# A change to a kernel

A Trainium2 kernel in raw Bass. Each change is traced through the code before it is run; then its result is given, and at the end why.

## The inputs

From the reference program:

~~~python
kernel_name = 'mk_sandwich_d1_jaxref_r4_e4b3e1'
~~~

The reference program's inputs, by name, type and shape:

~~~text
L0_attn_x: float32 [8, 512, 256]
L0_attn_W_qkv: float32 [768, 256]
L0_attn_W_o: float32 [256, 256]
L0_attn_W_LTM: float32 [16, 16, 16]
L0_attn_V_gs: float32 [16]
L0_attn_V_T0: float32 [16]
L0_attn_beta_tau: float32 [16]
L0_attn_beta_gm: float32 [16]
L0_attn_C_ch: float32 [16]
L0_attn_gamma: float32 [16]
L0_attn_alpha_ppd: float32 [1]
L0_attn_IC_threshold: float32 [1]
L0_ffn_W_fc: float32 [1024, 256]
L0_ffn_W_proj: float32 [256, 1024]
~~~

## The kernel

This version passes the check below. Parts that the changes do not touch are left out, as marked.

~~~python
from contextlib import ExitStack
import numpy as np
import concourse.bass as bass
from concourse import mybir
F32 = mybir.dt.float32
F32R = mybir.dt.float32r
ALU = mybir.AluOpType
ACT = mybir.ActivationFunctionType
AX = mybir.AxisListType
B, L, D, H, DK, F = 8, 512, 256, 16, 16, 1024
P = 128
KT = D // P
HALVES = KT
HH = H // HALVES
TILES = L // P
FT = F // P
# ... lines 17 to 24 stand in the diff
    mem, spikes = np.float32(0), 0
    for _ in range(STEPS):
        reset = np.float32(mem - np.float32(THRESHOLD) > 0)
        mem = np.float32(np.float32(BETA) * mem + y) - reset * np.float32(THRESHOLD)
        spikes += int(mem - np.float32(THRESHOLD) > 0)
    return spikes
def spike_drives():
    out = []
    for k in range(1, STEPS + 1):
        low, high = np.float32(0), np.float32(2)
        while np.nextafter(low, high, dtype=np.float32) < high:
            mid = np.float32((low + high) / 2)
            low, high = (mid, high) if spike_count(mid) < k else (low, mid)
        out.append(float(low))
    return out
DRIVES = spike_drives()
def step_features(s):
    j = s % HS
    first = j // 2 + 8 * (j % 2)
    return s // HS, (first, first + 4)
def build(nc, x, w_qkv, w_o, w_fc, w_proj, w_ltm, head_params, shared_params, ident, head_mask, pick, out):
    ctx = ExitStack()
    with ctx:
        def sb(name, shape, dt=F32):
            return ctx.enter_context(nc.sbuf_tensor(name, shape, dt))
        def ps(name, shape):
            return ctx.enter_context(nc.psum_tensor(name, shape, F32))
        def sem(name):
# ... lines 53 to 60 stand in the diff
        mean_sb = sb("mean_sb", [P, HH])
        wt = sb("wt", [P, HALVES * DK])
        hp = sb("hp", [P, 6, HALVES])
        shp = sb("shp", [P, 2])
        vn = sb("vn", [P, HALVES * DK])
        absv, zt, goc, marg, signm, sp_v, t0, t1, t2 = (
            sb(name, [P, HALVES * DK]) for name in "absv zt goc marg signm sp_v t0 t1 t2".split())
        gvt = sb("gvt", [P, HALVES])
        rch = sb("rch", [P, HALVES])
        ret = sb("ret", [P, HALVES * DK])
        coef = sb("coef", [P, HALVES * DK])
        wblk = sb("wblk", [P, HALVES, DK, HH])
        summer = sb("summer", [P, HALVES, 4, GRP, 4 * HH])
        eps_sb = sb("eps_sb", [P, 2])
        ksum = sb("ksum", [P, KT, H])
        stats = [sb(f"stats{i}", [P, TILES, 6]) for i in range(4)]
        moments = [sb(f"moments{i}", [P, 3, TILES]) for i in range(4)]
        dev = [sb(f"dev{i}", [P, TILES]) for i in range(4)]
# ... lines 79 to 84 stand in the diff
        kdev = sb("kdev", [P, TILES * HH])
        krd = sb("krd", [P, TILES * HH])
        krx = sb("krx", [P, TILES * HH, DK])
        kf = sb("kf", [P, HALVES, L])
        qf = sb("qf", [P, HALVES, L])
        vf = sb("vf", [P, L])
        vh = sb("vh", [P, HALVES, L], F32R)
        vl = sb("vl", [P, HALVES, L], F32R)
        hebb = sb("hebb", [P, 2, 2, L])
        state = sb("state", [P, NS, 2, L])
        prod = sb("prod", [P, NZ, 2, L])
        yt = sb("yt", [P, HALVES, L])
# ... lines 97 to 127 stand in the diff
        def run(eng, iteration):
            iteration(0, True, False, False, True)
            iteration(1, True, True, False, True)
# ... lines 131 to 135 left out
        def tokens(u):
            return slice(u * P, (u + 1) * P)
        def by_tile(a, b):
            return a[bass.ds(b * L, L), :].rearrange("(u p) d -> p u d", p=P)
        PASSES = ((0, 0), (0, 1), (1, 0))
        block = ctx.enter_context(nc.Block())
        @block.sync
        def _(sp):
            sp.dma_start(xa[:, :, :], by_tile(x, 0)).then_inc(S["x_in"], 16)
            sp.dma_start(ident_sb[:, :], ident).then_inc(S["tables_in"], 16)
            sp.dma_start(wqkv_raw, w_qkv.rearrange("(t p) n -> p t n", p=P)).then_inc(S["tables_in"], 16)
            sp.dma_start(mask_sb[:, :], head_mask).then_inc(S["tables_in"], 16)
            sp.dma_start(wt[:, :], w_ltm).then_inc(S["params_in"], 16)
            sp.dma_start(hp[:, :, :], head_params).then_inc(S["params_in"], 16)
# ... lines 150 to 156 stand in the diff
                    sp.dma_start(xa[:, :, :], by_tile(x, g + 1)).then_inc(S["x_in"], 16)
                if two_before:
                    sp.wait_ge(S["res_done"], at(g - 1))
                    sp.dma_start(by_tile(out, g - 2), x1k[:, :, :]).then_inc(S["out_done"], 16)
                if before:
                    if not two_before: sp.wait_ge(S["x1_done"], at(g))
                    sp.wait_ge(S["out_done"], at(16 * (g - 1)))
                    sp.dma_start(x1k[:, :, :], x1[:, :, :]).then_inc(S["keep_done"], 16)
                if now:
                    if not two_before: sp.wait_ge(S["n3_done"], at(TILES * g))
                    sp.wait_ge(S["keep_done"], at(16 * g))
                    sp.dma_start(x1[:, :, :], by_tile(x, g)).then_inc(S["again_in"], 16)
            run(sp, iteration)
            sp.wait_ge(S["out_done"], at(16 * B))
        @block.tensor
# ... lines 172 to 178 stand in the diff
                last.then_inc(S["xt_turned"], 1)
            def project(b, first_col, done):
                for t in range(KT):
                    for i, j in PASSES:
                        last = pe.matmul(p_a[:, :], wqkv_s[:, i, t, first_col:first_col + P], xt[:, j, t, :],
                                         start=(t == i == j == 0), stop=(t == KT - 1 and i == 1))
                last.then_inc(S[done], 1)
            def project_k(b, half):
                pe.wait_ge(S["xt_low"], at(KT * (b + 1)))
                pe.wait_ge(S["k_done"], at(2 * b + half))
                project(b, D + half * P, "k_proj")
            def project_v(b, half):
                pe.wait_ge(S["k_dev"], at(2 * b + half + 1))
                project(b, 2 * D + half * P, "v_proj")
            def project_q(b, half):
                pe.wait_ge(S["v_done"], at(2 * b + half + 1))
                project(b, half * P, "q_proj")
            def key_variance(b, half):
                pe.wait_ge(S["k_sq"], at(2 * b + half + 1))
                for u in range(TILES):
                    last = pe.matmul(p_a[:, u * HH:(u + 1) * HH], ksq[:, u * P:(u + 1) * P], mean_sb[:, :],
                                     start=True, stop=True)
                last.then_inc(S["k_var"], 1)
            def key_scale(b, half):
                pe.wait_ge(S["k_spread"], at(2 * b + half + 1))
                pe.wait_ge(S["q_done"], at(2 * b + half + 1))
                for u in range(TILES):
                    scale = krx[:, u * HH:(u + 1) * HH, :].rearrange("p h e -> p (h e)")
                    last = pe.transpose(p_a[:, tokens(u)], scale, ident_sb[:, :])
                last.then_inc(S["k_scale"], 1)
            def replicate(b, s):
                half, features = step_features(s)
                pe.wait_ge(S["hebb_done"], at(SLOTS * b + s - 1))
                if s % HS == 0:
                    pe.wait_ge(S["v_low"], at(2 * b + half + 1))
                for i, d in enumerate(features):
                    pe.matmul(p_rep[s % 2][:, i, :], pick_sb[:, d, :], vh[:, half, :], start=True, stop=False)
                    last = pe.matmul(p_rep[s % 2][:, i, :], pick_sb[:, d, :], vl[:, half, :], start=False, stop=True)
                last.then_inc(S["rep_done"], 1)
# ... lines 218 to 271 stand in the diff
            turn_x(0, 0)
            turn_x(0, 1)
            pe.wait_ge(S["qkv_low"], 1)
            project_k(0, 0)
            key_variance(0, 0)
            project_v(0, 0)
            project_q(0, 0)
            key_scale(0, 0)
            pe.wait_ge(S["weights_in"], 48)
# ... lines 281 to 322 stand in the diff
            act.wait_ge(S["setup_ready"], 1)
            nc.scalar.activation(zt[:, :], absv[:, :], ACT.Exp, scale=-1.0).then_inc(S["setup_exp"], 1)
            act.wait_ge(S["setup_ready"], 2)
            nc.scalar.activation(ret[:, :], goc[:, :], ACT.Exp, scale=-1.0)
            nc.scalar.activation(signm[:, :], marg[:, :], ACT.Tanh).then_inc(S["setup_exp"], 1)
            def deviation(n, b):
                act.wait_ge(S[f"n{n}_var"], at(b + 1))
                eps = eps_sb[:, 1:2] if n == 4 else eps_sb[:, 0:1]
                nc.scalar.activation(dev[n - 1][:, :], moments[n - 1][:, 2, :], ACT.Sqrt, bias=eps,
                                     scale=1.0 / D).then_inc(S[f"n{n}_dev"], 1)
            def norm(n, b, src, dst, used, count):
                act.wait_ge(S[f"n{n}_step"], at(2 * (b + 1)))
                act.wait_ge(S[used], at(count))
                for u in range(TILES):
                    nc.scalar.activation(dst[:, u, :], src[:, u, :], ACT.Identity, scale=rdev[n - 1][:, u:u + 1],
                                         bias=nmr[n - 1][:, u:u + 1]).then_inc(S[f"n{n}_done"], 1)
            def copy(src, dst, ready, count, done):
                act.wait_ge(S[ready], at(count))
# ... lines 341 to 349 stand in the diff
                nc.scalar.copy(kc[:, :], p_a[:, :])
                nc.scalar.activation(ksq[:, :], p_a[:, :], ACT.Square).then_inc(S["k_sq"], 1)
            def key_deviation(b, half):
                act.wait_ge(S["k_var"], at(2 * b + half + 1))
                nc.scalar.activation(kdev[:, :], p_a[:, 0:TILES * HH], ACT.Sqrt, bias=eps_sb[:, 0:1]).then_inc(
                    S["k_dev"], 1)
            def copy_v(b, half):
                act.wait_ge(S["v_low"], at(2 * b + half))
                copy(p_a[:, :], vf[:, :], "v_proj", 2 * b + half + 1, "v_done")
                copy(vf[:, :], vh[:, half, :], "v_done", 2 * b + half + 1, "v_high")
            def copy_q(b, half):
                act.wait_ge(S["prod_done"], at(SLOTS * (b - 1) + HS * (half + 1)))
# ... lines 362 to 431 stand in the diff
            v = nc.vector
            steps = [0]
            def step(ins):
# ... lines 435 to 437 left out
            def statistics(n, b, src, ready, count):
                dve.wait_ge(S[ready], at(count))
                dve.wait_ge(S[f"n{n}_var"], at(b))
                for u in range(TILES):
                    last = v.bn_stats(stats[n - 1][:, u, :], src[:, u, :])
                last.then_inc(S[f"n{n}_stats"], 1)
# ... lines 444 to 447 left out
                v.tensor_tensor(mo[:, 1, :], st[:, :, 1], st[:, :, 4], ALU.subtract).then_inc(S[f"n{n}_diff"], 1)
                v.tensor_tensor(mo[:, 2, :], st[:, :, 2], st[:, :, 5], ALU.add).then_inc(S[f"n{n}_diff"], 1)
                dve.wait_ge(S[f"n{n}_diff"], at(3 * b + 1))
                v.scalar_tensor_tensor(mo[:, 1, :], mo[:, 1, :], D / 4, mo[:, 1, :], ALU.mult, ALU.mult).then_inc(
# ... lines 452 to 454 left out
            def scales(n, b):
                dve.wait_ge(S[f"n{n}_dev"], at(b + 1))
                dve.wait_ge(S[f"n{n}_done"], at(TILES * b))
                v.reciprocal(rdev[n - 1][:, :], dev[n - 1][:, :]).then_inc(S[f"n{n}_step"], 1)
                dve.wait_ge(S[f"n{n}_step"], at(2 * b + 1))
                v.scalar_tensor_tensor(nmr[n - 1][:, :], moments[n - 1][:, 0, :], -0.5, rdev[n - 1][:, :], ALU.mult,
                                       ALU.mult).then_inc(S[f"n{n}_step"], 1)
            def key_reciprocal(b, half):
                dve.wait_ge(S["k_dev"], at(2 * b + half + 1))
                v.reciprocal(krd[:, :], kdev[:, :]).then_inc(S["k_rdev"], 1)
                dve.wait_ge(S["k_rdev"], at(2 * b + half + 1))
                v.tensor_copy(krx[:, :, :], krd[:, :].unsqueeze(2).broadcast_to([P, TILES * HH, DK])).then_inc(
                    S["k_spread"], 1)
            def norm_k(b, half):
# ... lines 469 to 483 stand in the diff
                if s % HS == 0:
                    dve.wait_ge(S["k_done"], at(2 * b + s // HS + 1))
                key = kf[:, s // HS, :].unsqueeze(1).broadcast_to([P, 2, L])
                v.tensor_tensor(hebb[:, s % 2, :, :], p_rep[s % 2][:, :, :], key, ALU.mult).then_inc(
                    S["hebb_done"], 1)
            def states(b, s):
                half, features = step_features(s)
                dve.wait_ge(S["hebb_done"], at(SLOTS * b + s + 1))
                dve.wait_ge(S["prod_done"], at(SLOTS * b + s + 1 - NS))
                for i, d in enumerate(features):
# ... lines 494 to 508 stand in the diff
            step(v.memset(summer[:, :, :, :, :], 0.0))
            statistics(1, 0, xa, "x_in", 16)
            dve.wait_ge(S["params_in"], 48)
            step(v.tensor_tensor(gvt[:, :], hp[:, 0, :], hp[:, 1, :], ALU.subtract))
            for half in range(HALVES):
                hs = slice(half * DK, (half + 1) * DK)
                last = v.tensor_scalar(vn[:, hs], wt[:, hs], gvt[:, half:half + 1], None, ALU.add)
            step(last)
# ... lines 517 to 530 left out
            for half in range(HALVES):
# ... lines 532 to 534 left out
                last = v.tensor_scalar(marg[:, hs], t0[:, hs], shp[:, 1:2], shp[:, 0:1], ALU.subtract, ALU.mult)
            last.then_inc(S["setup_ready"], 1)
            scales(1, 0)
            dve.wait_ge(S["tables_in"], 48)
            kw = wqkv_raw[:, :, D:2 * D].rearrange("p t (h e) -> p t h e", e=DK)
            v.tensor_scalar(mean_sb[:, :], mask_sb[:, :], 1.0 / DK, None, ALU.mult)
            for t in range(KT):
                last = v.tensor_reduce(ksum[:, t, :], kw[:, t, :, :], AX.X, ALU.add)
            step(last)
            step(v.tensor_scalar(ksum[:, :, :], ksum[:, :, :], 1.0 / DK, None, ALU.mult))
            for t in range(KT):
                v.tensor_tensor(kw[:, t, :, :], kw[:, t, :, :], ksum[:, t, :].unsqueeze(2).broadcast_to([P, H, DK]),
                                ALU.subtract).then_inc(S["centred"], 1)
            dve.wait_ge(S["qkv_high"], 1)
            v.tensor_tensor(wqkv_s[:, 1, :, :], wqkv_raw, wqkv_s[:, 0, :, :].bitcast(F32), ALU.subtract).then_inc(
                S["qkv_low"], 1)
# ... lines 551 to 554 left out
            for half in range(HALVES):
                hs = slice(half * DK, (half + 1) * DK)
                step(v.scalar_tensor_tensor(t0[:, hs], sp_v[:, hs], hp[:, 3, half:half + 1], t1[:, hs], ALU.mult,
                                            ALU.mult))
            dve.wait_ge(S["setup_exp"], 2)
            for half in range(HALVES):
# ... lines 561 to 569 stand in the diff
                hs = slice(half * DK, (half + 1) * DK)
                v.tensor_tensor(wblk[:, half, :, :], mask.broadcast_to([P, DK, HH]),
                                wt[:, hs].unsqueeze(2).broadcast_to([P, DK, HH]), ALU.mult)
                for dl in range(4):
                    by_group = coef[:, hs].rearrange("p (g l) -> p g l", g=GRP)[:, :, dl]
                    last = v.tensor_tensor(summer[:, half, dl, :, dl * HH:(dl + 1) * HH],
                                           mask.broadcast_to([P, GRP, HH]),
                                           by_group.unsqueeze(2).broadcast_to([P, GRP, HH]), ALU.mult)
            last.then_inc(S["tables_done"], 1)
            dve.wait_ge(S["tables_done"], 1)
# ... lines 580 to 608 stand in the diff
            p = nc.gpsimd
            def read(b, s):
                pool.wait_ge(S["state_done"], at(2 * (SLOTS * b + s + 1)))
                pool.wait_ge(S["sum_done"], at(HS * b + s // 2 - 1))
                if s % HS == 0:
                    pool.wait_ge(S["q_done"], at(2 * b + s // HS + 1))
                p.tensor_tensor(prod[:, s % NZ, :, :], state[:, s % NS, :, :],
                                qf[:, s // HS, :].unsqueeze(1).broadcast_to([P, 2, L]), ALU.mult).then_inc(
                    S["prod_done"], 1)
            def add_attention(b):
                pool.wait_ge(S["n2_done"], at(TILES * (b + 1)))
                pool.wait_ge(S["again_in"], at(16 * (b + 1)))
                p.tensor_tensor(x1[:, :, :], x1[:, :, :], oo[:, :, :], ALU.add).then_inc(S["x1_done"], 1)
            def add_feed_forward(b):
# ... lines 623 to 647 stand in the diff
    head_of = np.arange(P) // DK
    head_mask = (head_of[:, None] == np.arange(HH)[None, :]).astype(np.float32)
    pick = np.zeros((P, DK, P), np.float32)
    for d in range(DK):
        pick[d * HH + head_of, d, np.arange(P)] = 1.0
    return ident, head_mask, pick
def kernel(**inputs):
# ... lines 655 to 658 left out
    def by_value_feature(w):
        return w.reshape(HALVES, HH, DK, -1).transpose(0, 2, 1, 3).reshape(D, -1)
    w_qkv = a["L0_attn_W_qkv"]
    w_qkv = np.concatenate([w_qkv[:2 * D], by_value_feature(w_qkv[2 * D:])]).T
    w_o = by_value_feature(a["L0_attn_W_o"].T)
    w_ltm = a["L0_attn_W_LTM"].reshape(HALVES, HH, DK, DK).transpose(1, 3, 0, 2).reshape(P, HALVES * DK)
    names = ["V_gs", "V_T0", "beta_tau", "beta_gm", "C_ch", "gamma"]
    by_head = np.stack([a["L0_attn_" + n].reshape(HALVES, HH).T for n in names], 1)
    head_params = np.repeat(by_head, DK, 0)
    shared = np.broadcast_to(np.concatenate([a["L0_attn_alpha_ppd"], a["L0_attn_IC_threshold"]])[None], (P, 2))
    ident, head_mask, pick = constants()
# ... lines 670 to 676 left out
    for name, value in given.items():
        value = np.ascontiguousarray(value)
# ... lines 679 to 685 left out
~~~

## The check

Each version is built for the chip and then run in the instruction-level simulator with its race detector on. The run must end, and the outputs must be finite and agree with the reference within bounds. A version can fail by a data race, a semaphore race, a deadlock, NaN or inf, wrong values, a read of memory that it has not written, or a refusal by the build. The simulator fills memory that was never written with NaN and refuses most reads of bytes that still belong to an earlier tile. The race detector takes semaphore waits and drains, with what follows from them, as order. Queue order serves between TensorE's matmuls and transposes, except in the row-tile case below; on another engine it does not order a compute instruction's write after an earlier compute instruction's read, whatever the distance. It also counts as data races, when nothing orders them, two engines on one PSUM bank and 32-partition quadrant, reads included; two matmuls from different row tiles of one tiling mode into one bank and quadrant; and two Pool instructions in which different Q7 cores both read or both write the same 16 partitions, the cores being counted from each operand's start partition. A wait on an engine's compute instruction covers its earlier compute instructions. Most reads of SBUF or PSUM bytes last written under another tensor's name are refused, padding included.

## Change 1, to the kernel above

~~~diff
--- before.py
+++ after.py
@@ -17,8 +17,8 @@
 GRP = 4
 SLOTS = 16
 HS = SLOTS // HALVES
-NS = 2
-NZ = 4
+NS = 4
+NZ = 8
 LN_EPS = 1e-5
 STEPS, BETA, THRESHOLD = 5, 0.9, 1.0
 def spike_count(y):
@@ -53,8 +53,8 @@
             return ctx.enter_context(nc.semaphore(name))
         wqkv_s = sb("wqkv_s", [P, 2, KT, 3 * D], F32R)
         wfc_s = sb("wfc_s", [P, 2, KT, F], F32R)
-        wproj_s = sb("wproj_s", [P, 2, FT, D], F32R)
         wo_sb = sb("wo_sb", [P, HALVES, D])
+        wproj_sb = sb("wproj_sb", [P, FT, D])
         pick_sb = sb("pick_sb", [P, DK, P], F32R)
         ident_sb = sb("ident_sb", [P, P])
         mask_sb = sb("mask_sb", [P, HH])
@@ -79,6 +79,7 @@
         rdev = [sb(f"rdev{i}", [P, TILES]) for i in range(4)]
         nmr = [sb(f"nmr{i}", [P, TILES]) for i in range(4)]
         xa = sb("xa", [P, TILES, D])
+        xf = sb("xf", [P, KT, L])
         xt = sb("xt", [P, 2, KT, L], F32R)
         kc = sb("kc", [P, L])
         ksq = sb("ksq", [P, L])
@@ -97,31 +98,30 @@
         oo = sb("oo", [P, TILES, D])
         x1 = sb("x1", [P, TILES, D])
         x1k = sb("x1k", [P, TILES, D])
+        x1f = sb("x1f", [P, KT, L])
         x1t = sb("x1t", [P, 2, KT, L], F32R)
         hr = sb("hr", [P, 2, L])
-        hf = sb("hf", [P, 2, L])
-        ht = sb("ht", [P, 2, FT, L], F32R)
+        ht = sb("ht", [P, FT, L])
         yf = sb("yf", [P, TILES, D])
         spk = sb("spk", [P, TILES, D])
         raw = prod[:, :, :, :].rearrange("p z i l -> p (z i l)")
         wfc_raw = raw[:, 0:KT * F].rearrange("p (t n) -> p t n", t=KT)
-        wproj_raw = raw[:, KT * F:KT * F + FT * D].rearrange("p (f n) -> p f n", f=FT)
         wqkv_raw = hebb[:, :, :, :].rearrange("p z i l -> p (z i l)")[:, 0:KT * 3 * D].rearrange(
             "p (t n) -> p t n", t=KT)
         p_rep = [ps(f"p_rep{i}", [P, 2, L]) for i in range(2)]
-        p_y = [ps(f"p_y{i}", [P, L]) for i in range(HALVES)]
+        p_y = ps("p_y", [P, L])
         p_a = ps("p_a", [P, L])
-        p_c = ps("p_c", [P, L])
+        p_c = [ps(f"p_c{i}", [P, L]) for i in range(2)]
         S = {name: sem(name) for name in """
             x_in params_in tables_in weights_in again_in out_done keep_done
             setup_ready setup_exp centred qkv_high qkv_low wide_high wide_low tables_done setup_step
-            n1_stats n1_diff n1_var n1_dev n1_step n1_done  xt_turned xt_high xt_low
+            n1_stats n1_diff n1_var n1_dev n1_step n1_done  xt_turned xt_done xt_high xt_low
             k_proj k_sq k_var k_dev k_rdev k_spread k_scale k_done  v_proj v_done  q_proj q_done
             pick_in v_high v_low
             rep_done hebb_done state_done prod_done sum_done y_done
             o_proj o_done n2_stats n2_diff n2_var n2_dev n2_step n2_done x1_done
-            n3_stats n3_diff n3_var n3_dev n3_step n3_done  x1_turned x1t_high x1t_low
-            up_done relu_done h_done h_high h_low down_done yf_done
+            n3_stats n3_diff n3_var n3_dev n3_step n3_done  x1_turned x1t_done x1t_high x1t_low
+            up_done relu_done h_done down_done yf_done
             spike_step n4_stats n4_diff n4_var n4_dev n4_step n4_done res_done""".split()}
         def at(value):
             return max(value, 0) if isinstance(value, int) else value
@@ -150,7 +150,7 @@
             sp.dma_start(shp[:, :], shared_params).then_inc(S["params_in"], 16)
             sp.dma_start(wo_sb[:, :, :], w_o.rearrange("(t p) n -> p t n", p=P)).then_inc(S["weights_in"], 16)
             sp.dma_start(wfc_raw, w_fc.rearrange("(t p) n -> p t n", p=P)).then_inc(S["weights_in"], 16)
-            sp.dma_start(wproj_raw, w_proj.rearrange("(t p) n -> p t n", p=P)).then_inc(S["weights_in"], 16)
+            sp.dma_start(wproj_sb[:, :, :], w_proj.rearrange("(t p) n -> p t n", p=P)).then_inc(S["weights_in"], 16)
             def iteration(g, now, before, two_before, after):
                 if after:
                     sp.wait_ge(S["xt_turned"], at(KT * (g + 1)))
@@ -172,7 +172,7 @@
         def _(pe):
             def turn_x(b, t):
                 pe.wait_ge(S["k_done"], at(2 * b))
-                pe.wait_ge(S["xt_low"], at(KT * b + t))
+                pe.wait_ge(S["xt_done"], at(KT * b + t))
                 pe.wait_ge(S["n1_done"], at(TILES * (b + 1)))
                 for u in range(TILES):
                     last = pe.transpose(p_a[:, tokens(u)], xa[:, u, t * P:(t + 1) * P], ident_sb[:, :])
@@ -218,54 +218,52 @@
             def sums(b, m):
                 half, dl = m // 4, m % 4
                 if dl == 0:
-                    pe.wait_ge(S["y_done"], at(2 * (b - 1) + half + 1))
+                    pe.wait_ge(S["y_done"], at(2 * b + half))
                     pe.wait_ge(S["q_done"], at(2 * b + half + 1))
-                    pe.matmul(p_y[half][:, :], wblk[:, half, :, :].rearrange("p d h -> p (d h)"), qf[:, half, :],
+                    pe.matmul(p_y[:, :], wblk[:, half, :, :].rearrange("p d h -> p (d h)"), qf[:, half, :],
                               start=True, stop=False, skip_group_check=True)
                 pe.wait_ge(S["prod_done"], at(SLOTS * b + 2 * m + 2))
                 for grp in range(GRP):
                     s = 2 * m + grp // 2
-                    last = pe.matmul(p_y[half][32 * grp:32 * grp + 32, :], summer[:, half, dl, grp, :],
+                    last = pe.matmul(p_y[32 * grp:32 * grp + 32, :], summer[:, half, dl, grp, :],
                                      prod[:, s % NZ, grp % 2, :], start=False, stop=(dl == 3),
                                      skip_group_check=True)
                 last.then_inc(S["sum_done"], 1)
             def project_out(b, t):
                 pe.wait_ge(S["relu_done"], at(FT * b))
-                pe.wait_ge(S["yf_done"], at(TILES * (b - 1) + 2))
-                pe.wait_ge(S["o_done"], at(2 * b + t))
+                pe.wait_ge(S["yf_done"], at(TILES * b))
                 pe.wait_ge(S["y_done"], at(2 * (b + 1)))
                 for i in range(2):
                     for half in range(HALVES):
-                        last = pe.matmul(p_c[:, i * D:(i + 1) * D], yt[:, half, tokens(2 * t + i)], wo_sb[:, half, :],
-                                         start=(half == 0), stop=(half == HALVES - 1))
+                        last = pe.matmul(p_c[(t + 1) % 2][:, i * D:(i + 1) * D], yt[:, half, tokens(2 * t + i)],
+                                         wo_sb[:, half, :], start=(half == 0), stop=(half == HALVES - 1))
                 last.then_inc(S["o_proj"], 1)
             def turn_x1(b, t):
+                pe.wait_ge(S["n3_done"], at(TILES * (b + 1)))
                 pe.wait_ge(S["o_done"], at(2 * (b + 1)))
-                pe.wait_ge(S["yf_done"], at(TILES * b))
-                pe.wait_ge(S["x1t_low"], at(KT * b + t))
-                pe.wait_ge(S["n3_done"], at(TILES * (b + 1)))
+                pe.wait_ge(S["yf_done"], at(TILES * (b - 1) + 2 + t))
                 for u in range(TILES):
-                    last = pe.transpose(p_c[:, tokens(u)], oo[:, u, t * P:(t + 1) * P], ident_sb[:, :])
+                    last = pe.transpose(p_c[t][:, tokens(u)], oo[:, u, t * P:(t + 1) * P], ident_sb[:, :])
                 last.then_inc(S["x1_turned"], 1)
             def up(b, f):
                 pe.wait_ge(S["x1t_low"], at(KT * (b + 1)))
-                pe.wait_ge(S["relu_done"], at(FT * b + f))
+                pe.wait_ge(S["relu_done"], at(FT * b + f - 1))
+                if f == 1: pe.wait_ge(S["yf_done"], at(TILES * b))
                 for t in range(KT):
                     for i, j in PASSES:
-                        last = pe.matmul(p_c[:, :], wfc_s[:, i, t, f * P:(f + 1) * P], x1t[:, j, t, :],
+                        last = pe.matmul(p_c[(f + 1) % 2][:, :], wfc_s[:, i, t, f * P:(f + 1) * P], x1t[:, j, t, :],
                                          start=(t == i == j == 0), stop=(t == KT - 1 and i == 1))
                 last.then_inc(S["up_done"], 1)
             def down(b, u, part, next_too):
+                bank = p_c[(u + 1) % 2]
                 if part == 0:
-                    pe.wait_ge(S["h_low"], at(FT * (b + 1)))
-                    pe.wait_ge(S["relu_done"], at(FT * (b + 1)))
-                    pe.wait_ge(S["yf_done"], at(TILES * b + u))
-                    if next_too and u >= 2:
-                        pe.wait_ge(S["o_done"], at(2 * (b + 2)))
+                    pe.wait_ge(S["h_done"], at(FT * (b + 1)))
+                    if u >= 2: pe.wait_ge(S["yf_done"], at(TILES * b + u - 1))
+                    if next_too and u < 2: pe.wait_ge(S["o_done"], at(2 * (b + 1) + u + 1))
+                    if next_too and u == 3: pe.wait_ge(S["x1t_done"], at(KT * (b + 1) + 1))
                 for f in range(part * FT // 2, (part + 1) * FT // 2):
-                    for i, j in PASSES:
-                        last = pe.matmul(p_c[:, 0:D], ht[:, i, f, tokens(u)], wproj_s[:, j, f, :],
-                                         start=(f == i == j == 0), stop=(f == FT - 1 and i == 1))
+                    last = pe.matmul(bank[:, 0:D], ht[:, f, tokens(u)], wproj_sb[:, f, :],
+                                     start=(f == 0), stop=(f == FT - 1))
                 if part == 1:
                     last.then_inc(S["down_done"], 1)
             pe.wait_ge(S["tables_in"], 48)
@@ -281,42 +279,44 @@
             pe.wait_ge(S["pick_in"], 16)
             replicate(0, 0)
             pe.wait_ge(S["tables_done"], 1)
-            pe.wait_ge(S["wide_low"], 2)
+            pe.wait_ge(S["wide_low"], 1)
             def iteration(g, now, before, two_before, after):
+                b, b1, b2 = g + 1, g - 1, g - 2
                 for s in range(SLOTS):
                     if now and s < SLOTS - 1: replicate(g, s + 1)
+                    if before and s in (0, 2): sums(b1, 6 + s // 2)
+                    if now and s >= 4 and s % 2 == 0: sums(g, (s - 4) // 2)
                     if now:
-                        if s == 0: project_k(g, 1)
-                        if s == 1: key_variance(g, 1)
-                        if s == 2: project_v(g, 1)
-                        if s == 3: project_q(g, 1)
-                        if s == 4: key_scale(g, 1)
+                        if s == 1: project_k(g, 1)
+                        if s == 2: key_variance(g, 1)
+                        if s == 3: project_v(g, 1)
+                        if s == 5: project_q(g, 1)
+                        if s == 6: key_scale(g, 1)
+                    if after:
+                        if s == 6: turn_x(b, 0)
+                        if s == 7: turn_x(b, 1)
+                        if s == 9: project_k(b, 0)
+                        if s == 10: key_variance(b, 0)
+                        if s == 11: project_v(b, 0)
+                        if s == 13: project_q(b, 0)
+                        if s == 14: key_scale(b, 0)
                     if two_before:
-                        if s < 3: up(g - 2, 5 + s)
-                        if s == 3:
-                            down(g - 2, 0, 0, before)
-                            down(g - 2, 0, 1, before)
-                        if 4 <= s < 6: down(g - 2, 1, s - 4, before)
-                    if before and s == 5:
-                        project_out(g - 1, 0)
-                        project_out(g - 1, 1)
-                    if two_before and 6 <= s < 10: down(g - 2, s // 2 - 1, s % 2, before)
-                    if after:
-                        if s == 6:
-                            turn_x(g + 1, 0)
-                            turn_x(g + 1, 1)
-                        if s == 7: project_k(g + 1, 0)
-                        if s == 8: key_variance(g + 1, 0)
-                        if s == 9: project_v(g + 1, 0)
-                        if s == 10: project_q(g + 1, 0)
-                        if s == 12: key_scale(g + 1, 0)
+                        if s == 0:
+                            up(b2, 3)
+                            up(b2, 4)
+                        if 1 <= s < 4: up(b2, 4 + s)
+                        if 5 <= s < 11: down(b2, (s - 5) // 2, (s - 5) % 2, before)
+                    if before and s == 4:
+                        project_out(b1, 0)
+                        project_out(b1, 1)
                     if before and s == 11:
-                        turn_x1(g - 1, 0)
-                        turn_x1(g - 1, 1)
-                    if before and s >= 11: up(g - 1, s - 11)
-                    if before and s in (0, 2): sums(g - 1, 6 + s // 2)
-                    if now and s >= 4 and s % 2 == 0: sums(g, (s - 4) // 2)
-                    if after and s == SLOTS - 1: replicate(g + 1, 0)
+                        turn_x1(b1, 0)
+                        turn_x1(b1, 1)
+                    if two_before and s == 12:
+                        down(b2, 3, 0, before)
+                        down(b2, 3, 1, before)
+                    if before and s >= 13: up(b1, s - 13)
+                    if after and s == SLOTS - 1: replicate(b, 0)
             run(pe, iteration)
         @block.scalar
         def _(act):
@@ -341,9 +341,10 @@
                 nc.scalar.copy(dst, src).then_inc(S[done], 1)
             def norm1(b):
                 norm(1, b, xa, xa, "x_in", 16 * (b + 1))
-            def copy_xt(b):
-                for t in range(KT):
-                    copy(p_a[:, :], xt[:, 0, t, :], "xt_turned", KT * b + t + 1, "xt_high")
+            def copy_xt(b, t):
+                act.wait_ge(S["xt_low"], at(KT * (b - 1) + t + 1))
+                copy(p_a[:, :], xf[:, t, :], "xt_turned", KT * b + t + 1, "xt_done")
+                copy(xf[:, t, :], xt[:, 0, t, :], "xt_done", KT * b + t + 1, "xt_high")
             def square_k(b, half):
                 act.wait_ge(S["k_proj"], at(2 * b + half + 1))
                 act.wait_ge(S["k_done"], at(2 * b + half))
@@ -362,70 +363,73 @@
                 copy(p_a[:, :], qf[:, half, :], "q_proj", 2 * b + half + 1, "q_done")
             def copy_y(b, half):
                 act.wait_ge(S["o_proj"], at(2 * b))
-                copy(p_y[half][:, :], yt[:, half, :], "sum_done", HS * b + 4 * (half + 1), "y_done")
+                copy(p_y[:, :], yt[:, half, :], "sum_done", HS * b + 4 * (half + 1), "y_done")
             def copy_o(b, t):
                 act.wait_ge(S["x1_turned"], at(KT * b))
-                copy(p_c[:, :], oo[:, 2 * t:2 * t + 2, :].rearrange("p u d -> p (u d)"), "o_proj", 2 * b + t + 1,
+                copy(p_c[(t + 1) % 2][:, :], oo[:, 2 * t:2 * t + 2, :].rearrange("p u d -> p (u d)"), "o_proj", 2 * b + t + 1,
                      "o_done")
-            def copy_x1t(b):
-                for t in range(KT):
-                    copy(p_c[:, :], x1t[:, 0, t, :], "x1_turned", KT * b + t + 1, "x1t_high")
+            def copy_x1t(b, t):
+                act.wait_ge(S["x1t_low"], at(KT * (b - 1) + t + 1))
+                copy(p_c[t][:, :], x1f[:, t, :], "x1_turned", KT * b + t + 1, "x1t_done")
+                copy(x1f[:, t, :], x1t[:, 0, t, :], "x1t_done", KT * b + t + 1, "x1t_high")
             def hidden(b, f):
                 act.wait_ge(S["up_done"], at(FT * b + f + 1))
                 act.wait_ge(S["h_done"], at(FT * b + f - 1))
-                act.wait_ge(S["h_low"], at(FT * b + f - 1))
-                nc.scalar.activation(hr[:, f % 2, :], p_c[:, :], ACT.Relu).then_inc(S["relu_done"], 1)
+                nc.scalar.activation(hr[:, f % 2, :], p_c[(f + 1) % 2][:, :], ACT.Relu).then_inc(S["relu_done"], 1)
                 act.wait_ge(S["relu_done"], at(FT * b + f + 1))
-                nc.scalar.activation(hf[:, f % 2, :], hr[:, f % 2, :], ACT.Square).then_inc(S["h_done"], 1)
-                copy(hf[:, f % 2, :], ht[:, 0, f, :], "h_done", FT * b + f + 1, "h_high")
+                nc.scalar.activation(ht[:, f, :], hr[:, f % 2, :], ACT.Square).then_inc(S["h_done"], 1)
             def copy_yf(b, u):
-                act.wait_ge(S["spike_step"], at(STEPS * b))
-                copy(p_c[:, 0:D], yf[:, u, :], "down_done", TILES * b + u + 1, "yf_done")
+                act.wait_ge(S["n4_step"], at(2 * b))
+                copy(p_c[(u + 1) % 2][:, 0:D], yf[:, u, :], "down_done", TILES * b + u + 1, "yf_done")
             deviation(1, 0)
             norm1(0)
             act.wait_ge(S["centred"], KT)
             nc.scalar.copy(wqkv_s[:, 0, :, :], wqkv_raw).then_inc(S["qkv_high"], 1)
-            copy_xt(0)
+            copy_xt(0, 0)
+            copy_xt(0, 1)
             square_k(0, 0)
             key_deviation(0, 0)
             copy_v(0, 0)
             copy_q(0, 0)
             act.wait_ge(S["weights_in"], 48)
             nc.scalar.copy(wfc_s[:, 0, :, :], wfc_raw).then_inc(S["wide_high"], 1)
-            nc.scalar.copy(wproj_s[:, 0, :, :], wproj_raw).then_inc(S["wide_high"], 1)
             def iteration(g, now, before, two_before, after):
                 b, b1, b2 = g + 1, g - 1, g - 2
                 for s in range(SLOTS):
-                    if two_before and s < 3: hidden(b2, 5 + s)
+                    if before and s == 3: copy_y(b1, 1)
+                    if two_before:
+                        if s == 0: hidden(b2, 3)
+                        if s < 4: hidden(b2, 4 + s)
                     if now:
-                        if s == 0: square_k(g, 1)
-                        if s == 1: key_deviation(g, 1)
-                        if s == 2: copy_v(g, 1)
-                        if s == 3: copy_q(g, 1)
-                    if after and s == 3: deviation(1, b)
-                    if two_before and s == 3: copy_yf(b2, 0)
-                    if before and s == 3: copy_y(b1, 1)
-                    if two_before and s == 5: copy_yf(b2, 1)
-                    if before and s == 5:
+                        if s == 1: square_k(g, 1)
+                        if s == 2: key_deviation(g, 1)
+                        if s == 3: copy_v(g, 1)
+                    if after and s == 1: deviation(1, b)
+                    if after and s == 3: norm1(b)
+                    if before and s == 4:
                         copy_o(b1, 0)
                         copy_o(b1, 1)
-                    if after and s == 5: norm1(b)
-                    if after and s == 6: copy_xt(b)
+                    if now and s == 5: copy_q(g, 1)
                     if before and s == 6: deviation(2, b1)
-                    if after and s == 7: square_k(b, 0)
+                    if two_before and s in (6, 8, 10): copy_yf(b2, s // 2 - 3)
+                    if after and s == 6: copy_xt(b, 0)
                     if before and s == 7: norm(2, b1, oo, oo, "x1_done", b1)
-                    if two_before and s == 7: copy_yf(b2, 2)
-                    if after and s == 8: key_deviation(b, 0)
-                    if after and s == 9: copy_v(b, 0)
-                    if two_before and s == 9: copy_yf(b2, 3)
+                    if after and s == 7: copy_xt(b, 1)
                     if before and s == 9: deviation(3, b1)
+                    if after and s == 9: square_k(b, 0)
                     if before and s == 10: norm(3, b1, x1, oo, "x1_done", b1 + 1)
-                    if after and s == 10: copy_q(b, 0)
-                    if before and s == 11: copy_x1t(b1)
-                    if before and s >= 11: hidden(b1, s - 11)
+                    if after and s == 10: key_deviation(b, 0)
+                    if before and s == 11:
+                        copy_x1t(b1, 0)
+                        copy_x1t(b1, 1)
                     if now and s == 11: copy_y(g, 0)
-                    if two_before and s == 12: deviation(4, b2)
-                    if two_before and s == 13: norm(4, b2, spk, spk, "res_done", b2)
+                    if after and s == 11: copy_v(b, 0)
+                    if two_before and s == 12: copy_yf(b2, 3)
+                    if after and s == 13: copy_q(b, 0)
+                    if before and s >= 13: hidden(b1, s - 13)
+                    if two_before and s == 15:
+                        deviation(4, b2)
+                        norm(4, b2, spk, spk, "res_done", b2)
             run(act, iteration)
         @block.vector
         def _(dve):
@@ -469,15 +473,6 @@
                 dve.wait_ge(S["k_scale"], at(2 * b + half + 1))
                 dve.wait_ge(S["hebb_done"], at(SLOTS * (b - 1) + HS * (half + 1)))
                 v.tensor_tensor(kf[:, half, :], p_a[:, :], kc[:, :], ALU.mult).then_inc(S["k_done"], 1)
-            def low_x(b, source, into, high, low):
-                for t in range(KT):
-                    dve.wait_ge(S[high], at(KT * b + t + 1))
-                    v.tensor_tensor(into[:, 1, t, :], source[:, :], into[:, 0, t, :].bitcast(F32),
-                                    ALU.subtract).then_inc(S[low], 1)
-            def low_v(b, half):
-                dve.wait_ge(S["v_high"], at(2 * b + half + 1))
-                v.tensor_tensor(vl[:, half, :], vf[:, :], vh[:, half, :].bitcast(F32), ALU.subtract).then_inc(
-                    S["v_low"], 1)
             def hebbian(b, s):
                 dve.wait_ge(S["rep_done"], at(SLOTS * b + s + 1))
                 dve.wait_ge(S["state_done"], at(2 * (SLOTS * b + s - 1)))
@@ -494,15 +489,16 @@
                     r = half * DK + d
                     v.tensor_tensor_scan(state[:, s % NS, i, :], ret[:, r:r + 1].broadcast_to([P, L]),
                                          hebb[:, s % 2, i, :], 0.0, ALU.mult, ALU.add).then_inc(S["state_done"], 1)
-            def spikes(b, j):
+            def spikes(b, pair, j):
+                two = slice(2 * pair, 2 * pair + 2)
                 if j == 0:
-                    dve.wait_ge(S["yf_done"], at(TILES * (b + 1)))
+                    dve.wait_ge(S["yf_done"], at(TILES * b + 2 * (pair + 1)))
                     dve.wait_ge(S["res_done"], at(b))
-                    v.tensor_scalar(spk[:, :, :], yf[:, :, :], DRIVES[0], None, ALU.is_gt).then_inc(
+                    v.tensor_scalar(spk[:, two, :], yf[:, two, :], DRIVES[0], None, ALU.is_gt).then_inc(
                         S["spike_step"], 1)
                 else:
-                    dve.wait_ge(S["spike_step"], at(STEPS * b + j))
-                    v.scalar_tensor_tensor(spk[:, :, :], yf[:, :, :], DRIVES[j], spk[:, :, :], ALU.is_gt,
+                    dve.wait_ge(S["spike_step"], at(2 * STEPS * b + STEPS * pair + j))
+                    v.scalar_tensor_tensor(spk[:, two, :], yf[:, two, :], DRIVES[j], spk[:, two, :], ALU.is_gt,
                                            ALU.add).then_inc(S["spike_step"], 1)
             v.memset(eps_sb[:, 0:1], LN_EPS)
             v.memset(eps_sb[:, 1:2], LN_EPS * STEPS ** 2)
@@ -561,9 +557,7 @@
                 hs = slice(half * DK, (half + 1) * DK)
                 step(v.scalar_tensor_tensor(coef[:, hs], signm[:, hs], hp[:, 5, half:half + 1], t0[:, hs], ALU.mult,
                                             ALU.mult))
-            low_x(0, p_a, xt, "xt_high", "xt_low")
             key_reciprocal(0, 0)
-            low_v(0, 0)
             norm_k(0, 0)
             mask = mask_sb[:, :].unsqueeze(1)
             for half in range(HALVES):
@@ -580,29 +574,25 @@
             def iteration(g, now, before, two_before, after):
                 b, b1, b2 = g + 1, g - 1, g - 2
                 for s in range(SLOTS):
-                    ends = (g, s - 1) if s > 0 else (g - 1, SLOTS - 1)
-                    ending = now if s > 0 else before
+                    ends = (g, s - 1) if s > 0 else (b1, SLOTS - 1)
                     if now: hebbian(g, s)
-                    if ending: states(*ends)
-                    if now and s == 2: key_reciprocal(g, 1)
-                    if after and s == 2: statistics(1, b, xa, "x_in", 16 * (b + 1))
-                    if now and s == 3: low_v(g, 1)
-                    if after and s == 4: scales(1, b)
-                    if now and s == 5: norm_k(g, 1)
-                    if before and s == 6: statistics(2, b1, oo, "o_done", 2 * (b1 + 1))
-                    if after and s == 6: low_x(b, p_a, xt, "xt_high", "xt_low")
-                    if before and s == 7: scales(2, b1)
-                    if after and s == 9: key_reciprocal(b, 0)
-                    if before and s == 9: statistics(3, b1, x1, "x1_done", b1 + 1)
-                    if after and s == 10: low_v(b, 0)
-                    if before and s == 10: scales(3, b1)
-                    if before and s == 11: low_x(b1, p_c, x1t, "x1t_high", "x1t_low")
-                    if two_before and s in (10, 11, 12):
-                        for j in {10: (0,), 11: (1, 2), 12: (3, 4)}[s]:
-                            spikes(b2, j)
-                    if two_before and s == 12: statistics(4, b2, spk, "spike_step", STEPS * (b2 + 1))
-                    if two_before and s == 13: scales(4, b2)
-                    if after and s == 13: norm_k(b, 0)
+                    if now if s > 0 else before: states(*ends)
+                    if after and s == 0: statistics(1, b, xa, "x_in", 16 * (b + 1))
+                    if after and s == 2: scales(1, b)
+                    if now and s == 3: key_reciprocal(g, 1)
+                    if before and s == 5: statistics(2, b1, oo, "o_done", 2 * (b1 + 1))
+                    if before and s == 6: scales(2, b1)
+                    if now and s == 7: norm_k(g, 1)
+                    if before and s == 8: statistics(3, b1, x1, "x1_done", b1 + 1)
+                    if before and s == 9: scales(3, b1)
+                    if after and s == 11: key_reciprocal(b, 0)
+                    if two_before and s in (10, 13):
+                        for j in (0, 1, 2): spikes(b2, s // 12, j)
+                    if two_before and s in (11, 14):
+                        for j in (3, 4): spikes(b2, s // 12, j)
+                    if two_before and s == 14: statistics(4, b2, spk, "spike_step", 2 * STEPS * (b2 + 1))
+                    if after and s == 15: norm_k(b, 0)
+                    if two_before and s == 15: scales(4, b2)
             run(dve, iteration)
         @block.gpsimd
         def _(pool):
@@ -623,25 +613,34 @@
                 pool.wait_ge(S["n4_done"], at(TILES * (b + 1)))
                 pool.wait_ge(S["keep_done"], at(16 * (b + 1)))
                 p.tensor_tensor(x1k[:, :, :], x1k[:, :, :], spk[:, :, :], ALU.add).then_inc(S["res_done"], 1)
-            def low_h(b, f):
-                pool.wait_ge(S["h_high"], at(FT * b + f + 1))
-                p.tensor_tensor(ht[:, 1, f, :], hf[:, f % 2, :], ht[:, 0, f, :].bitcast(F32), ALU.subtract).then_inc(
-                    S["h_low"], 1)
+            def rest(value, high, low, ready, count, done):
+                pool.wait_ge(S[ready], at(count))
+                p.tensor_tensor(low, value, high.bitcast(F32), ALU.subtract).then_inc(S[done], 1)
+            def low_x(b, t):
+                rest(xf[:, t, :], xt[:, 0, t, :], xt[:, 1, t, :], "xt_high", KT * b + t + 1, "xt_low")
+            def low_x1(b, t):
+                rest(x1f[:, t, :], x1t[:, 0, t, :], x1t[:, 1, t, :], "x1t_high", KT * b + t + 1, "x1t_low")
+            def low_v(b, half):
+                rest(vf[:, :], vh[:, half, :], vl[:, half, :], "v_high", 2 * b + half + 1, "v_low")
+            p.dma_start(pick_sb[:, :, :], pick).then_inc(S["pick_in"], 16)
+            low_x(0, 0)
+            low_x(0, 1)
+            low_v(0, 0)
+            rest(wfc_raw, wfc_s[:, 0, :, :], wfc_s[:, 1, :, :], "wide_high", 1, "wide_low")
+            pool.wait_ge(S["wide_low"], 1)
             def iteration(g, now, before, two_before, after):
+                b, b1, b2 = g + 1, g - 1, g - 2
                 for s in range(SLOTS):
                     if s > 0 and now: read(g, s - 1)
-                    if s == 0 and before: read(g - 1, SLOTS - 1)
-                    if two_before and s < 3: low_h(g - 2, 5 + s)
-                    if before and s == 8: add_attention(g - 1)
-                    if before and s >= 11: low_h(g - 1, s - 11)
-                    if two_before and s == 14: add_feed_forward(g - 2)
-            p.dma_start(pick_sb[:, :, :], pick).then_inc(S["pick_in"], 16)
-            for n, (raw_w, split) in enumerate(((wfc_raw, wfc_s), (wproj_raw, wproj_s))):
-                pool.wait_ge(S["wide_high"], n + 1)
-                p.tensor_tensor(split[:, 1, :, :], raw_w, split[:, 0, :, :].bitcast(F32), ALU.subtract).then_inc(
-                    S["wide_low"], 1)
-            pool.wait_ge(S["wide_low"], 2)
-            pool.wait_ge(S["qkv_low"], 1)
+                    if s == 0 and before: read(b1, SLOTS - 1)
+                    if now and s == 4: low_v(g, 1)
+                    if before and s == 7: add_attention(b1)
+                    if after and s in (7, 8): low_x(b, s - 7)
+                    if before and s == 12:
+                        low_x1(b1, 0)
+                        low_x1(b1, 1)
+                    if after and s == 12: low_v(b, 0)
+                    if two_before and s == 15: add_feed_forward(b2)
             run(pool, iteration)
 def constants():
     ident = np.eye(P, dtype=np.float32)
~~~

### Trace

1. The diff, hunk by hunk.
 - Constants: `NS` 2→4, `NZ` 4→8 (`state`, `prod` rings).
 - SBUF: `wproj_s` (split) becomes `wproj_sb` (F32); `xf`, `x1f` are added; `hf` goes; `ht` becomes F32 `[P, FT, L]`.
 - PSUM: `p_y` becomes one bank, `p_c` a list of two.
 - Semaphores: `xt_done`, `x1t_done` added; `h_high`, `h_low` dropped.
 - SP: `w_proj` is loaded straight into `wproj_sb`.
 - PE: new waits in `turn_x`, `sums`, `project_out`, `turn_x1`, `up`, `down`; new order in `iteration`.
 - ACT: `copy_xt`, `copy_x1t`, `hidden`, `copy_yf` changed, and the order too.
 - DVE: `low_x`, `low_v` leave; `spikes` works on pairs.
 - Pool: `rest` takes over the low parts; `low_h` leaves.

2. Does it fit? PSUM: `p_rep` takes 2×2 banks, `p_y` 1, `p_a` 1, `p_c` 2, so 8 of 8. SBUF growth: `wproj` −8192, `xf` and `x1f` +8192, `hf` −4096, `ht` −16384, `state` +8192, `prod` +16384, net +4096 bytes per partition. The full sum:
 - Weights: 12288 + 16384 + 8192 + 2048 + 8192 = 47104.
 - Small tables, `wblk`, `summer`, statistics: about 8336, making 55440.
 - `xa`, `xf`, `xt`, `kc`, `ksq`: 20480, making 75920.
 - `kdev`, `krd`, `krx`: 2304. `kf`, `qf`, `vf`, `vh`, `vl`: 18432, making 96656.
 - `hebb` 8192, `state` 16384, `prod` 32768, `yt` 4096, making 158096.
 - `oo`, `x1`, `x1k`, `x1f` 16384; `x1t` 8192; `hr` 4096; `ht` 16384; `yf`, `spk` 8192, making 211344.

 The Trainium skill (SBUF page) leaves about 208 KiB, 212992 bytes. Rounding small tiles to 32 bytes adds under 400, so it fits with over 1 KiB to spare.

3. Rings. `read` waits `sum_done` ≥ `HS * b + s // 2 - 1`, which was exact for four slots and is stricter than needed for eight. Can the strictness stall? `read(0,7)` needs `sum_done` 2, from `sums(0,1)` on PE at s=6, which needs `prod_done` 4; no cycle. `states` uses `+ 1 - NS`, so with four slots s=6 needs `prod_done` 3, which frees slot 2. Closed.

4. Weight setup. `wfc_raw` is the first 8192 bytes of `prod`. ACT reads it (`wide_high`), Pool reads it and then waits `wide_low` 1 before its first `read`, so the overwrite is ordered. The removed `pool.wait_ge(S["qkv_low"], 1)` concerned `hebb`, which DVE alone overwrites; `hebbian(0,0)` waits `rep_done`, and PE waited `qkv_low` before that. PE waits `weights_in` 48 before using `wproj_sb`. Closed.

5. `xf` and `p_a`. `copy_xt(b, t)` waits `xt_low` ≥ `KT*(b-1)+t+1`, so Pool has finished the old `xf[:, t]`. The copy waits `xt_turned`, a later PE instruction than the older projections, so overwriting `xt` is ordered. `turn_x(1,1)` needs `xt_done` 3, given by `copy_xt(1,0)`. `project_k(b,0)` needs `xt_low` 2(b+1), which follows both copies out of `p_a`. Closed.

6. Single `p_y`. `sums(g,0)` at s=4 waits `y_done` ≥ 2g; `copy_y(g-1,1)` stands on ACT at s=3 and needs `sum_done` 8g, complete when PE has done `sums(g-1,7)` at s=2. `sums(g,4)` at s=12 waits 2g+1, from `copy_y(g,0)` at ACT s=11, after `sums(g,3)` at PE s=10. Closed.

7. `p_c` uses in PE order, trip g: `up(b2,3..7)` at s=0 to 3, `project_out(b1,0)` and `(b1,1)` at s=4, `down(b2,0..2)` at s=5 to 10, `turn_x1(b1, ·)` at s=11, `down(b2,3)` at s=12, `up(b1,0..2)` at s=13 to 15. Is every wait met by something earlier?
 - `up(b1,1)` at s=14 waits `yf_done` ≥ 4·b1 = 4(b2+1), after `down(b2,3)` at s=12: satisfiable.
 - `turn_x1(b1,t)` waits 4(b1−1)+2+t = 4·b2+2 or +3; `down(b2,0..2)` precede it: satisfiable.
 - `down(b2,0)` waits `o_done` ≥ `2 * (b + 1) + u + 1` = 2·b1+1, so `copy_o(b1,0)`, hence `project_out(b1,0)`, must come first.

8. `project_out(b, t)` itself waits `pe.wait_ge(S["yf_done"], at(TILES * b))`, where the removed line had `TILES * (b - 1) + 2`. Its argument is `b1`.
 - g=0: `before` is False, so it is not issued.
 - g=1: b1=0, the wait is ≥ 0 and passes.
 - g=2: b1=1, b2=0, the wait is `yf_done` ≥ 4.

 Who raises `yf_done`? Only `copy_yf`, one for each `down_done`. At g=2, `two_before` first becomes true, so no `down` was issued in trips 0 and 1. The downs of batch 0 are issued at s=5 to 12 of this trip, behind the wait at s=4 on the same PE stream.

9. Can anything else free it? `yf_done` is 0 at that point. ACT in trip 2 does `hidden(0,3..7)`, `copy_y(1,1)`, then `copy_o(1,0)` at s=4, which waits `o_proj` ≥ 3, and that needs `project_out(1,0)`. ACT stops there, before `copy_yf(0,0)` at s=6, which in any case waits `down_done` 1, which PE has not reached. The PE wait needs four tiles of batch 0, whose matmuls stand later in the same program, and `down(0,0)` in turn needs `o_done` 3 from this `project_out`. The cycle has no outside exit. A middle trip, g=5, has the same form: b1=4 needs 16, while only 12 exist (batches 0 to 2).

10. Could lines 131 to 135, left out, alter this? They drive the later trips; eight batches each need `project_out` with b1 up to 7, and `iteration` fixes its place ahead of `down(b2, ·)`. The printed lines suffice.

11. Remaining places, briefly. `hidden` alternates two banks, and `up` waits `relu_done` ≥ FT·b+f−1, freeing the bank of f−2. Pool's `rest` touches SBUF only. `spikes` counts ten steps per batch, and `statistics(4)` waits `2 * STEPS * (b2 + 1)`. None of these is met before the stall.

12. Weighing: no space or operand refusal, and no unordered access, was found in trips 0 and 1. The stall in trip 2 is certain on every schedule: PE waits for `yf_done` 4 before issuing the matmuls that lead to it. The forecast is a deadlock.

Verdict before the run: it deadlocks (chance of passing: 3 in 100).

### Result

The version deadlocked.

~~~text
DeadlockException: Deadlock detected!
simulate(): machine quiescent with 6 timeline(s) still parked — deadlock:
  Core 0: ACT waits for PE, PE waits for ACT.
  The program has branches, so an instruction said to be still to come may never run.
  Core 0: ACT is stuck at I-1896 (TensorCopy, kernel.py:341): o_proj (Sem147) is 2 and must be >= 3. PE I-815 (Matmult, kernel.py:238) would add 1, but comes 4 instructions after I-811, where PE is stuck; 5 more instructions would add to it.
  Core 0: PE is stuck at I-811 (EventSemaphore, just before kernel.py:238): yf_done (Sem170) is 0 and must be >= 4. ACT I-1919 (TensorCopy, kernel.py:341) would add 1, but comes 9 instructions after I-1896, where ACT is stuck; 15 more instructions would add to it.
  Core 0: SP is stuck at I-3880 (FusedRegOps, just before kernel.py:160): res_done (Sem178) is 0 and must be >= 1. PL I-3781 (TensorTensor, kernel.py:615) would add 1, but comes 44 instructions after I-3672, where PL is stuck; 3 more instructions would add to it.
  Core 0: DVE is stuck at I-2880 (EventSemaphore, just before kernel.py:446): o_done (Sem148) is 2 and must be >= 4. ACT I-1896 (TensorCopy, kernel.py:341) would add 1, but ACT is stuck at it; 5 more instructions would add to it.
  Core 0: PL is stuck at I-3672 (EventSemaphore, just before kernel.py:605): state_done (Sem143) is 74 and must be >= 76. DVE I-2774 (TensorScalarPtr, kernel.py:490) adds 1 on each pass of its loop, and DVE is stuck in that loop at I-2880; 65 more instructions would add to it.
~~~

## Trying a fix

Steps 8 and 9 found it: PE, stuck at I-811 with `yf_done` 0 of 4, is `project_out(1, 0)`, and ACT's `o_proj` 2 of 3 is `copy_o(1, 0)`. The repair must count only tiles finished before this trip, `TILES * (b - 1)`.

~~~diff
--- before.py
+++ after.py
@@ -232,5 +232,5 @@
             def project_out(b, t):
                 pe.wait_ge(S["relu_done"], at(FT * b))
-                pe.wait_ge(S["yf_done"], at(TILES * b))
+                pe.wait_ge(S["yf_done"], at(TILES * (b - 1)))
                 pe.wait_ge(S["y_done"], at(2 * (b + 1)))
                 for i in range(2):
~~~

Trip 2 now asks for 0 and trip 5 for 12, all raised in earlier trips. Both `p_c` banks stay guarded: `relu_done` at `FT * b` covers the last `up` reads, and `down` waits for `o_done`. The later trips, never reached before, are the risk. In them `down`, `turn_x1`, `spikes` and `copy_yf` each wait for something earlier, and the slot counts hold. A race hidden there or a value bound remains possible. Chance of passing: 88 in 100.

The patched version passed the check.

The run confirms that the deadlock is gone and that no second fault lay behind it in the later trips; the patched version was not run on a chip. The patch cures the fault and gives up nothing of the change. It adds no order from batch 1 on: `up(b2, 1)`, earlier on PE, has already waited for the same count. No other printed wait has the slip.

## Why change 1 failed

A wait may count only increments that can come without the instructions behind it on its own stream. The rule follows from each engine's in-order stream: PE issues nothing past an unmet wait.

Before the change, two tiles of `down(g - 2, ...)` stood ahead of `project_out`, and `TILES * (b - 1) + 2` counted just those and the batches before. The change puts all four behind it.

A chip would hang too: by the code, each engine's wait depends on an increment behind the other's.

The trace in hindsight. The forecast was right, and steps 8 and 9 decided it. One sentence is false: step 11 says that none of its places is met before the stall. `up` and `hidden` of batch 0 run in trips 1 and 2 before it, since PE has passed its `relu_done` wait for 8 when it stops, and Pool's `rest` runs from the setup on; only `spikes` and `statistics(4)` lie wholly past the stall. The forecast did not rest on it. Steps 8 to 10 rested partly on left-out lines 131 to 135 for the later trips; the printed `>= 4` fits only b1 = 1 in `TILES * b`, which settles that for the stall. The first run also settles that the build accepts the space of step 2 and the operands, and that nothing stopped the run earlier. Step 11's orders past the stall were not exercised by that run; the patched version differs in the one wait only, and it passed.

To carry over. When a software-pipelined kernel's work is moved on an engine's stream, recompute each wait count at the first trip where every stage is active, and check that neither the increments it asks for nor anything that they depend on, through other engines too, stands behind the wait on its own stream.
